# A change to a kernel

A Trainium2 kernel in raw Bass. Each change is traced through the code before it is run; then its result is given, and at the end why.

## The inputs

The reference program's inputs, by name, type and shape:

~~~text
x: float32 [4, 512, 512]
ctx_1024: float32 [4, 512, 256]
L0_attn_Wq: float32 [512, 512]
L0_attn_Wk: float32 [512, 512]
L0_attn_Wv: float32 [512, 512]
L0_attn_Wo: float32 [512, 512]
L0_attn_splat_positions: float32 [16, 8, 32]
L0_attn_splat_directions: float32 [16, 8, 32]
L0_attn_splat_log_scales: float32 [16, 8]
L0_attn_splat_log_amplitudes: float32 [16, 8]
L0_attn_directional_strength: float32 []
L0_attn_gsa_strength: float32 []
L0_xattn_in_proj_w: float32 [512, 256]
L0_xattn_conv_w: float32 [512, 4]
L0_xattn_conv_b: float32 [512]
L0_xattn_x_proj_w: float32 [48, 512]
L0_xattn_dt_proj_w: float32 [512, 16]
L0_xattn_dt_proj_b: float32 [512]
L0_xattn_A_log: float32 [512, 16]
L0_xattn_D: float32 [512]
L0_ffn_w_gate_up: float32 [4096, 512]
L0_ffn_w_proj: float32 [512, 2048]
~~~

## The kernel

This version passes the check below. Parts that the changes do not touch are left out, as marked.

~~~python
from contextlib import ExitStack
import concourse.bass as bass
from concourse import mybir
F32 = mybir.dt.float32
F32R = mybir.dt.float32r
BF16 = mybir.dt.bfloat16
F16 = mybir.dt.float16
ALU = mybir.AluOpType
ACT = mybir.ActivationFunctionType
AX_X = mybir.AxisListType.X
P = 128
B, S, H = 4, 512, 512
NH, D, NS = 16, 32, 8
DM, DI, DS, DR, DC = 256, 512, 16, 16, 4
HID = 4 * H
GS = 64
KT = H // P
KC = DM // P
NG = NH * D // P
HG = P // D
NT = HID // P
NQ = 3 * KT * P // GS
HALVES_EARLY = 9
SCALE = float(D) ** -0.5
LN_EPS = 1e-5
RMS_EPS = 2.0 ** -23
EXP_LN_SET = 6
F_RING = 3
def decoder_layer(nc, x, ctx_in, Wq, Wk, Wv, Wo, pos, dirs, log_scales, log_amps, dir_strength,
                  gsa_strength, in_proj, conv_w, conv_b, x_proj, dt_proj, dt_bias, A_log, D_skip,
                  w_gu, w_proj, out):
    with ExitStack() as stack:
        def sb(name, shape, dt=F32):
            return stack.enter_context(nc.sbuf_tensor(name, shape, dt))
        def sem(name):
            return stack.enter_context(nc.semaphore(name))
        def dram(name, shape, dt=F32):
            return nc.dram_tensor(name, shape, dt, kind="Internal").ap()
# ... lines 39 to 43 left out
        ps = stack.enter_context(nc.psum_tensor("ps", [P, 8, 512], F32))
        W = sb("W", [P, 4, KT, H])
# ... lines 46 to 60 left out
        POSSQ, NPD, NINV, AMP, DIRS, ONEMD, BL, ONEMB = range(8)
        NONEMB, NBL, EPS = 11, 12, 13
        DL = sb("DL", [P, KT, S])
        DU = sb("DU", [P, KT, S])
        YA = sb("YA", [P, KT, S])
        dA = sb("dA", [P, 2, 2, S])
        ST = sb("ST", [P, 2, 2, S])
        BC = sb("BC", [P, 2, 2, S])
        CN = sb("CN", [P, KT, DM])
        XIN = sb("XIN", [P, KT, H])
        X1 = sb("X1", [P, KT, H])
        XA = sb("XA", [P, KT, S])
        V = sb("V", [P, KT, H])
        XHL = V[:, :, :].bitcast(F16).rearrange("p k (z s) -> p z k s", z=2)
        QS = [sb(f"QS{i}", [P, HG, S], F32R) for i in range(2)]
        KS = [sb(f"KS{i}", [P, HG, S], F32R) for i in range(2)]
        HL = QS[1]
        PT = sb("PT", [P, 2, HG, S])
        QKP = PT[:, 1, :, :].bitcast(F32R)
        U = PT[:, 0, :, :]
        XP = PT[:, 1, :, :]
        QAK = sb("QAK", [P, 5, S])
        SG = QAK[:, 0:2, :]
        HT = QAK[:, 2:4, :]
        SQ = QAK[:, 4, :]
        CT = QAK[:, 3:5, :]
        MX = sb("MX", [P, 2, KT, HG])
        BR = sb("BR", [HG, S], F32R)
        RD = sb("RD", [P, S])
        XD = sb("XD", [P, S])
        GU = sb("GU", [P, 2, KT, 2 * P], BF16)
        WP = sb("WP", [P, 2, H], F32R)
        BST = sb("BST", [P, KT, 6])
        MV = sb("MV", [P, KT, 2])
        VE = sb("VE", [P, KT])
        RS = sb("RS", [P, KT])
        KSUM = sb("KSUM", [P, 2])
# ... lines 98 to 105 left out
        s_x, s_fill, s_ev, s_q32, s_hi, s_lo = (sem(n) for n in ("s_x", "s_fill", "s_ev", "s_q32", "s_hi", "s_lo"))
        s_part = [sem(f"s_part{i}") for i in range(2)]
# ... lines 108 to 140 left out
        QW = NQ * GS
# ... lines 142 to 153 left out
        def groups(ap):
            return ap.rearrange("p (g s) -> p g s", s=GS)
        def wide(ap):
            return ap.unsqueeze(2).broadcast_to((P, NQ, GS))
        def since(engine, semaphore, count):
            if type(count) is not int or count > 0:
                engine.wait_ge(semaphore, count)
        block = stack.enter_context(nc.Block())
        def dt_bank(bb, e):
            return ps[:, 4 + e if type(bb) is int and bb == 0 else F_RING, :]
        def half(bb, n, a):
            return 2 * DS * bb + 2 * n + a
        all_halves = [(n, a) for n in range(DS) for a in range(2)]
        early, late = all_halves[:HALVES_EARLY], all_halves[HALVES_EARLY:]
        EARLY_FROM = NT + 1 - HALVES_EARLY
        PROJ_PLACES = (*range(4, 11), 12, 14)
        def tile_halves(t):
            return early[t - EARLY_FROM:t - EARLY_FROM + 1] if t >= EARLY_FROM else []
        def places(first):
            return range(4 * KT) if first else PROJ_PLACES
        def todo(first):
            return early + late if first else late
        def vector_adds(i, first):
            return i < (3 * KT if first else 6)
        def fill_halves(r, first):
            return [todo(first)[places(first).index(r)]] if r in places(first) else []
        def slot_halves(j, first):
            rest = todo(first)[len(places(first)):]
            upto = [len(rest) * share // 14 for share in (0, 3, 6, 9, 12, 14)]
            mine = rest[upto[j]:upto[j + 1]]
            if j == NG:
                return [mine]
            if j < NG - 1:
                third = len(mine) // 3
                return [[], mine[:third], [], mine[third:]]
            return [mine[len(mine) * c // KT:len(mine) * (c + 1) // KT] for c in range(KT)]
        X_CHUNK = [[4, 8, 12, 16, 16]] + [[0, 4, 10, 16, 16]] * (NG - 2)
        X_AHEAD = X_CHUNK[0][0]
        ROWS1 = (2, 3, 0, 1)
        UNITS = ((0, 0), (1, 0), (0, 1), (1, 1), (2, 0), (3, 0), (2, 1), (3, 1))
        FILL_BANKS = (0, 2, 1, 0, 2, 1, 0, 1, 6, 7, 0, 1, 6, 7, 6, 7)
        GU_USES = NT // 2
        @block.sync
        def _(sp):
            def load_small():
                n = 0
                for dst, src in (
                    (in_nat, in_proj.rearrange("(e p) d -> p e d", p=P)),
# ... lines 202 to 218 left out
            def load_x(b):
                since(sp, s_r1, KT * b)
                sp.dma_start(XIN[:, :, :], x[b].rearrange("(r p) c -> p r c", p=P)).then_inc(s_x, 16)
            def load_ctx(bb):
                since(sp, s_ct, KC * bb)
                sp.dma_start(CN[:, :, :], ctx_in[bb].rearrange("(r p) c -> p r c", p=P)).then_inc(s_cn, 16)
            def load_bc(bb, n):
                if type(bb) is not int or bb > 0 or n >= 2:
                    sp.wait_ge(s_prod, half(bb, n - 2, 1) + 1)
                sp.wait_ge(s_bcw, 16 * bb + 16)
                rows = bc_rows[bb].rearrange("(z n) s -> z n s", z=2)[:, n, :]
                sp.dma_start(BC[:, n % 2, :, :], rows.partition_broadcast(P)).then_inc(s_bc[n % 2], 16)
            def store_bc(bb):
                sp.wait_ge(s_xdc, bb + 1)
                sp.dma_start(bc_rows[bb], XD[DR:DR + 2 * DS, :]).then_inc(s_bcw, 16)
            def load_stack(b, j):
                i = j % 2
                if j >= 2:
                    sp.wait_ge(s_s, 2 * KT * NG * b + 2 * KT * (j - 1))
                else:
                    sp.wait_ge(s_part[j], 32 * KT * b + 64)
                for r, (zq, zk) in enumerate(((0, 0), (0, 1), (1, 0))):
                    for z, dst, part in ((0, QS[i], zq), (1, KS[i], zk)):
                        src = qk_parts[b, z, part, P * j:P * j + P, :].rearrange("(h p) s -> p h s", p=D)
                        sp.dma_start(dst[D * r:D * r + D, :, :].bitcast(F32), src).then_inc(s_stack[i], 16)
            def load_next_bc(b, halves):
                for n, a in halves:
                    if a == 0 and n + 1 < DS:
                        load_bc(b, n + 1)
            def attention_phase(b, last=False):
# ... lines 249 to 253 left out
                for u, (j, z) in enumerate(UNITS):
                    sp.wait_ge(s_hi, 2 * NG * b + u + 1)
                    sp.dma_start(qk_parts[b, z, 0, P * j:P * j + P, :], QKP[:, u % 2, :].bitcast(F32)).then_inc(s_part[u % 2], 16)
                    sp.wait_ge(s_lo, 2 * NG * b + u + 1)
                    sp.dma_start(qk_parts[b, z, 1, P * j:P * j + P, :], QKP[:, 2 + u % 2, :].bitcast(F32)).then_inc(s_part[u % 2], 16)
                    if u in (2, 3):
                        load_stack(b, j)
# ... lines 261 to 286 left out
            def load_weights(t, a):
                since(sp, s_wb, t - 1)
                w = wt[a].rearrange("p (m k c) -> p m k c", m=3, k=KT)
                for m in range(2):
                    sp.dma_start(wt[a][:, m * H:(m + 1) * H], w_gu[bass.ds(t * P + m * HID, P), :]).then_inc(s_wt[a], 16)
                sp.dma_start(w[:, 2, :, :], w_proj.rearrange("(k p) c -> p k c", p=P)[:, :, bass.ds(t * P, P)]).then_inc(s_wt[a], 16)
            def store_weights(t):
                sp.wait_ge(s_wev, 2 * t + 1)
                sp.dma_start(gu_tiles[t], GUo[:, :]).then_inc(s_wst[0], 16)
                sp.wait_ge(s_wev, 2 * t + 2)
                sp.dma_start(proj_tiles[t], WPo.bitcast(F32)).then_inc(s_wst[1], 16)
# ... lines 298 to 307 left out
            def weight_pair(i, last):
                for a in range(2):
                    t = 2 * i + a
                    if not last:
                        load_weights(t + 2, a)
                    if type(t) is not int or t > 0:
                        store_weights(t - 1)
# ... lines 315 to 334 left out
            sp.wait_ge(s_out, 16 * KT * B)
        @block.gpsimd
        def _(pool):
            def dBu(bb, n, a):
                g = half(bb, n, a)
                pool.wait_ge(s_du, bb + 1)
                pool.wait_ge(s_bc[n % 2], 16 * (DS // 2) * bb + 16 * (n // 2 + 1))
                if type(bb) is not int or bb > 0 or n > 0:
                    pool.wait_ge(s_yacc, g - 1)
                nc.gpsimd.tensor_tensor(ST[:, a, :, :], DU[:, 2 * a:2 * a + 2, :],
                                        BC[:, n % 2, 0:1, :].broadcast_to((P, 2, S)), ALU.mult).then_inc(s_dBu, 1)
            def rstd(b, k):
                for i, r in enumerate(ROWS1 if k == 0 else range(KT)):
                    pool.wait_ge(s_ve, 3 * KT * b + KT * k + i + 1)
                    nc.gpsimd.tensor_tensor(RS[:, r:r + 1], VE[:, r:r + 1], mhalf[:, r:r + 1], ALU.pow).then_inc(s_rs, 1)
            def add_y(bb, n, a):
                g = half(bb, n, a)
                pool.wait_ge(s_prod, g + 1)
                if type(bb) is not int or g > 0:
                    pool.wait_ge(s_yacc, g)
                if n == 0 and a == 0:
                    pool.wait_ge(s_ya, KT * (bb + 1))
                ya = YA[:, 2 * a:2 * a + 2, :]
                nc.gpsimd.tensor_tensor(ya, ya, ST[:, a, :, :], ALU.add).then_inc(s_yacc, 1)
            def attention_phase(b):
                first = type(b) is int and b == 0
                halves = todo(first)
                def half_step(n, a):
                    i = halves.index((n, a))
                    dBu(b, n, a)
                    if i > 0 and not vector_adds(i - 1, first):
                        add_y(b, *halves[i - 1])
                for r in range(4 * KT):
                    u = r - 2 * KT
                    if u >= 0:
                        pool.wait_ge(s_hi, 2 * NG * b + u + 1)
                        if u >= 2:
                            pool.wait_ge(s_part[u % 2], 32 * KT * b + 32 * (u // 2))
                        nc.gpsimd.tensor_tensor(QKP[:, 2 + u % 2, :], PT[:, 0, u % 2, :], QKP[:, u % 2, :].bitcast(F32),
                                                ALU.subtract).then_inc(s_lo, 1)
                    for n, a in fill_halves(r, first):
                        half_step(n, a)
                for z in range(2):
                    pool.wait_ge(s_dist, 2 * b + z + 1)
                    pool.wait_ge(s_pj2, 2 * b + z + 1)
                    nc.gpsimd.tensor_tensor(X1[:, 2 * z + 1, :], X1[:, 2 * z, :], X1[:, 2 * z + 1, :], ALU.subtract).then_inc(s_perp, 1)
                for j in range(NG + 1):
                    for chunk in slot_halves(j, first):
                        for n, a in chunk:
                            half_step(n, a)
                add_y(b, *halves[-1])
                rstd(b, 0)
            def ffn_phase(b, last):
                rstd(b, 1)
                for t in range(NT):
                    if not last:
                        for n, a in tile_halves(t):
                            dBu(b + 1, n, a)
                    pool.wait_ge(s_h, NT * b + t + 1)
                    if t > 0:
                        pool.wait_ge(s_acc, NT * b + t)
                    dst = RD[:, :] if t == 0 else SQ
                    nc.gpsimd.tensor_tensor(dst, HT[:, t % 2, :], HT[:, t % 2, :], ALU.mult).then_inc(s_sq, 1)
                    pool.wait_ge(s_sq, NT * b + t + 1)
                    if t == 0:
                        pool.sem_inc(s_acc, 1)
                    else:
                        nc.gpsimd.tensor_tensor(RD[:, :], RD[:, :], SQ, ALU.add).then_inc(s_acc, 1)
                if not last:
                    for n, a in tile_halves(NT):
                        dBu(b + 1, n, a)
                pool.wait_ge(s_ms, b + 1)
                nc.gpsimd.tensor_tensor(RS[:, :], VE[:, :], mhalf[:, :], ALU.pow).then_inc(s_inv, 1)
                rstd(b, 2)
            made = [0]
            def link(ins):
                made[0] += 1
                ins.then_inc(s_pool, 1)
                pool.wait_ge(s_pool, made[0])
            for buf in (xpT[:, :, :], dtT[:, :], ident[:, :], ones_bd[:, :], pos_bd[:, :, :], dir_bd[:, :, :]):
                link(nc.gpsimd.memset(buf, 0.0))
# ... lines 416 to 426 left out
            nc.gpsimd.affine_select(out=head_mask[:, :, :], in_=head_mask[:, :, :], compare_op=ALU.is_ge, fill=0.0,
                                    base=NS - 1, pattern=[[NS, NH], [0, D]], channel_multiplier=-1).then_inc(s_const, 1)
            nc.gpsimd.tensor_copy(identb[:, :], ident[:, :]).then_inc(s_const, 1)
            def weight_pair(i, last):
                for a in range(2):
                    t = 2 * i + a
                    pool.wait_ge(s_qc, 7 * t + 7)
                    nc.gpsimd.tensor_tensor(wq_[a], wb[a], wq_[a], ALU.add).then_inc(s_qr, 1)
            for i in range(3):
                weight_pair(i, False)
# ... lines 437 to 449 left out
        def _(act):
            def exp_dA(bb, n, a):
                g = half(bb, n, a)
                act.wait_ge(s_dl, bb + 1)
                if type(bb) is not int or bb > 0 or n > 0:
                    act.wait_ge(s_scan, g - 1)
                for e in range(2):
                    last = nc.scalar.activation(dA[:, a, e, 1:S], DL[:, 2 * a + e, 1:S], ACT.Exp,
                                                scale=Aneg[:, 2 * a + e, n:n + 1])
                last.then_inc(s_dA, 1)
            def prep_context(bb):
                for k in range(KC):
                    act.wait_ge(s_ct, KC * bb + k + 1)
                    nc.scalar.copy(CT[:, k, :], ps[:, 4 + k, :]).then_inc(s_ctc, 1)
            def prep_in(bb, e):
                act.wait_ge(s_ip, KT * bb + e + 1)
                bank = ps[:, 4 + (2 + e) % 4, :]
                nc.scalar.copy(XP[:, e, :], bank).then_inc(s_xp, 1)
                nc.scalar.activation(U[:, e, :], bank, ACT.Identity, bias=chan[:, 0, e:e + 1],
                                     scale=convw[:, e, DC - 1:DC]).then_inc(s_xp, 1)
            def prep_u(bb, e):
                act.wait_ge(s_cv, 3 * KT * bb + 3 * (e + 1))
                nc.scalar.activation(U[:, e, :], U[:, e, :], ACT.Silu).then_inc(s_u, 1)
            def prep_xd(bb):
                act.wait_ge(s_xd, bb + 1)
                since(act, s_bcw, 16 * bb)
                nc.scalar.copy(XD[:, :], ps[:, F_RING, :]).then_inc(s_xdc, 1)
            def prep_abs(bb, e):
                act.wait_ge(s_dt, KT * bb + e + 1)
                if e == 0 and (type(bb) is not int or bb > 0):
                    since(act, s_dA, 2 * DS * bb)
                nc.scalar.activation(DL[:, e, :], dt_bank(bb, e), ACT.Abs, bias=chan[:, 1, e:e + 1]).then_inc(s_abs, 1)
            def softplus_exp(bb):
                act.wait_ge(s_abs, KT * bb + KT)
                nc.scalar.activation(DL[:, :, :], DL[:, :, :], ACT.Exp, scale=-1.0).then_inc(s_spe, 1)
            def softplus_ln(bb):
                act.wait_ge(s_spe, bb + 1)
                nc.scalar.activation(DL[:, :, :], DL[:, :, :], ACT.Ln, bias=1.0).then_inc(s_ln, 1)
            def prep_skip(bb, e):
                act.wait_ge(s_u, KT * bb + e + 1)
                nc.scalar.activation(YA[:, e, :], U[:, e, :], ACT.Copy, scale=chan[:, 2, e:e + 1]).then_inc(s_ya, 1)
            def bias_row(b, j):
                act.wait_ge(s_tm, NG * b + j + 1)
                since(act, s_brd, 16 * NG * b + 16 * j)
                nc.scalar.mul(BR[:, :], ps[0:HG, 0, :], -1.0).then_inc(s_br, 1)
                act.wait_ge(s_br, NG * b + j + 1)
                act.dma_start(QS[j % 2][3 * D:3 * D + 1, :, :].bitcast(F32), BR[:, :].bitcast(F32)).then_inc(s_brd, 16)
            def splat_exps(b):
                for z in range(2):
                    act.wait_ge(s_perp, 2 * b + z + 1)
                    nc.scalar.activation(X1[:, 2 * z, :], X1[:, 2 * z, :], ACT.Exp, scale=par[:, NINV:NINV + 1])
                    nc.scalar.activation(X1[:, 2 * z + 1, :], X1[:, 2 * z + 1, :], ACT.Exp,
                                         scale=par[:, NINV:NINV + 1]).then_inc(s_gexp, 1)
            def load_exp_ln():
                nc.scalar.add_instruction(mybir.InstLoadActFuncSet(
                    name=nc.get_next_instruction_name(), act_func_set_id=EXP_LN_SET))
            def inverse_start(b, j):
                act.wait_ge(s_pv, KT * NG * b + KT * (j + 1))
                nc.scalar.activation(RD[:, :], ps[:, 7, :], ACT.Ln).then_inc(s_lnd, 1)
                act.wait_ge(s_lnd, NG * b + j + 1)
                nc.scalar.activation(RD[:, :], RD[:, :], ACT.Exp, scale=-1.0).then_inc(s_rd, 1)
            def x_transposed(b):
                for r in range(KT):
                    act.wait_ge(s_fill, 4 * KT * b + r + 1)
                    nc.scalar.copy(XA[:, r, :], ps[:, FILL_BANKS[r], :]).then_inc(s_ev, 1)
            def attention_phase(b):
# ... lines 516 to 523 left out
                for u in range(2 * NG):
                    bank = ps[:, FILL_BANKS[2 * KT + u], :]
                    act.wait_ge(s_fill, 4 * KT * b + 2 * KT + u + 1)
                    if u >= 2:
                        act.wait_ge(s_gsa, NG * b + u // 2)
                        act.wait_ge(s_lo, 2 * NG * b + u - 1)
                    nc.scalar.copy(PT[:, 0, u % 2, :], bank)
                    nc.scalar.square(PT[:, 0, 2 + u % 2, :], bank).then_inc(s_q32, 1)
                    if u >= 2:
                        act.wait_ge(s_part[u % 2], 32 * KT * b + 32 * (u // 2))
                    nc.scalar.copy(QKP[:, u % 2, :], bank).then_inc(s_hi, 1)
                    for n, a in fill_halves(2 * KT + u, first):
                        exp_dA(b, n, a)
                bias_row(b, 0)
                for z in range(2):
                    act.wait_ge(s_gsa, NG * (b + 1))
# ... lines 540 to 542 left out
                    nc.scalar.activation(X1[:, 2 * z + 1, :], ps[:, 3 + 2 * z, :], ACT.Square,
                                         bias=par[:, NPD:NPD + 1]).then_inc(s_pj2, 1)
                for j in range(NG):
                    halves = slot_halves(j, first)
                    if j > 0:
                        inverse_start(b, j - 1)
                    for kt in range(KT):
                        for n, a in halves[kt]:
                            exp_dA(b, n, a)
                        for p in range(2):
                            s = 2 * (KT * j + kt) + p
                            act.wait_ge(s_s, 2 * KT * NG * b + s + 1)
                            if KT * j + kt >= 2:
                                act.wait_ge(s_pv, KT * NG * b + KT * j + kt - 1)
                            elif kt == 0:
                                act.wait_ge(s_lo, 2 * NG * (b + 1))
                            else:
                                act.wait_ge(s_part[0], 32 * KT * (b + 1))
                                act.wait_ge(s_part[1], 32 * KT * (b + 1))
                            nc.scalar.activation(PT[:, kt % 2, 2 * p:2 * p + 2, :], ps[:, 2 + 2 * p:4 + 2 * p, :],
                                                 ACT.Exp, scale=SCALE).then_inc(s_exp, 1)
                        if j == 0 and kt == 0:
                            splat_exps(b)
                        if j == NG - 1 and kt == 0:
                            act.wait_ge(s_den, b + 1)
                            nc.scalar.activation(X1[:, 2, :], ps[:, 0, :], ACT.Ln, bias=par[:, EPS:EPS + 1]).then_inc(s_lnden, 1)
                            act.wait_ge(s_lnden, b + 1)
                            nc.scalar.activation(X1[:, 2, :], X1[:, 2, :], ACT.Exp, scale=-1.0).then_inc(s_rden, 1)
                            act.wait_ge(s_kat, b + 1)
                            nc.scalar.copy(QAK[:, 2, :], ps[:, 1, :]).then_inc(s_ka, 1)
                        if j + 1 < NG and kt == KT - 1:
                            bias_row(b, j + 1)
                inverse_start(b, NG - 1)
                for n, a in slot_halves(NG, first)[0]:
                    exp_dA(b, n, a)
            def ffn_phase(b, last):
                if not last:
                    prep_context(b + 1)
                for i, r in enumerate(ROWS1):
                    act.wait_ge(s_lnx, 3 * KT * b + i + 1)
                    nc.scalar.activation(V[:, r, :], X1[:, r, :], ACT.Silu).then_inc(s_z, 1)
# ... lines 584 to 640 left out
            def round_weights(t, a, pair):
                act.wait_ge(s_wt[a], 48 * pair + 48)
                since(act, s_qr, t - 1)
                nc.scalar.copy(wb[a], wt[a]).then_inc(s_wb, 1)
                act.wait_ge(s_wb, t + 1)
                nc.scalar.activation(wab[a], wb[a], ACT.Abs)
                nc.scalar.sign(wsg[a], wb[a]).then_inc(s_wabs, 1)
            def weights_out(t, a):
                act.wait_ge(s_wtr, t + 1)
                since(act, s_wst[0], 16 * t)
                src = ps[:, a, :].bitcast(BF16).rearrange("p (m k c) -> p k m c", m=2, k=KT)
                nc.scalar.copy(GUo[:, :].rearrange("p (k m c) -> p k m c", m=2, k=KT), src).then_inc(s_wev, 1)
                since(act, s_wst[1], 16 * t)
                nc.scalar.copy(WPo, ps[:, 2, :].bitcast(BF16)[:, 0:H]).then_inc(s_wev, 1)
            def weight_pair(i, last):
                for a in range(2):
                    t = 2 * i + a
                    if a == 0 or not last:
                        round_weights(t + 1, 1 - a, i + a)
                    if type(t) is not int or t > 0:
                        weights_out(t - 1, 1 - a)
# ... lines 662 to 693 left out
        def _(dve):
            def scan_half(bb, n, a):
                g = half(bb, n, a)
                st = ST[:, a, :, :]
                flat = st.rearrange("p e s -> p (e s)")
                dve.wait_ge(s_dA, g + 1)
                dve.wait_ge(s_dBu, g + 1)
                nc.vector.tensor_tensor_scan(flat, dA[:, a, :, :].rearrange("p e s -> p (e s)"), flat, 0.0,
                                             ALU.mult, ALU.add).then_inc(s_scan, 1)
                dve.wait_ge(s_scan, g + 1)
                nc.vector.tensor_tensor(st, st, BC[:, n % 2, 1:2, :].broadcast_to((P, 2, S)), ALU.mult).then_inc(s_prod, 1)
            def add_y(bb, n, a):
                g = half(bb, n, a)
                st = ST[:, a, :, :]
                dve.wait_ge(s_prod, g + 1)
                if n == 0 and a == 0:
                    dve.wait_ge(s_ya, KT * (bb + 1))
                ya = YA[:, 2 * a:2 * a + 2, :]
                nc.vector.tensor_tensor(ya, ya, st, ALU.add).then_inc(s_yacc, 1)
            def conv(bb, e):
                for k in range(DC - 2, -1, -1):
                    s = DC - 1 - k
                    n = 3 * KT * bb + 3 * e + s - 1
                    dve.wait_ge(s_xp, 2 * KT * bb + 2 * (e + 1))
                    since(dve, s_cv, n)
                    nc.vector.scalar_tensor_tensor(out=U[:, e, s:S], in0=XP[:, e, 0:S - s], scalar=convw[:, e, k:k + 1],
                                                   in1=U[:, e, s:S], op0=ALU.mult, op1=ALU.add).then_inc(s_cv, 1)
            def relu_dt(bb, e):
                dve.wait_ge(s_abs, KT * bb + e + 1)
                nc.vector.tensor_scalar(DU[:, e, :], dt_bank(bb, e), chan[:, 1, e:e + 1], 0.0, ALU.add, ALU.max).then_inc(s_rel, 1)
            def softplus_end(bb):
                dve.wait_ge(s_ln, bb + 1)
                dve.wait_ge(s_rel, KT * bb + KT)
                nc.vector.tensor_tensor(DL[:, :, :], DL[:, :, :], DU[:, :, :], ALU.add).then_inc(s_dl, 1)
                dve.wait_ge(s_dl, bb + 1)
                dve.wait_ge(s_u, KT * bb + KT)
                nc.vector.tensor_tensor(DU[:, :, :], DL[:, :, :], U, ALU.mult).then_inc(s_du, 1)
            def layernorm(b, k, add, split=None):
                base = 3 * KT * b + KT * k
                rows = ROWS1 if k == 0 else range(KT)
                for i in range(KT + 1):
# ... lines 735 to 744 left out
                    if i > 0:
                        r = rows[i - 1]
                        dve.wait_ge(s_rs, base + i)
                        nc.vector.tensor_scalar(X1[:, r, :], X1[:, r, :], MV[:, r, 0:1], RS[:, r:r + 1],
                                                ALU.subtract, ALU.mult).then_inc(s_lnx, 1)
                    if i > 1 and split:
                        split(i - 2)
            def max_tiles(b, j, lo, hi):
                for i in range(lo, hi):
                    n = 16 * j + i
                    h, qt = i // KT, i % KT
                    dve.wait_ge(s_xs, 16 * NG * b + n + 1)
                    nc.vector.tensor_reduce(MX[:, j % 2, qt, h:h + 1], ps[:, n % 2, :], AX_X, ALU.max).then_inc(s_mx, 1)
            def normalise(b, j):
                dr, vr = X1[:, 0, :], X1[:, 1, :]
                dve.wait_ge(s_rd, NG * b + j + 1)
                nc.vector.tensor_tensor(dr, ps[:, 7, :], RD[:, :], ALU.mult)
                nc.vector.scalar_tensor_tensor(out=vr, in0=ps[:, 6, :], scalar=par[:, NONEMB:NONEMB + 1],
                                               in1=RD[:, :], op0=ALU.mult, op1=ALU.mult).then_inc(s_nrm, 1)
                dve.wait_ge(s_nrm, NG * b + j + 1)
                nc.vector.scalar_tensor_tensor(out=XA[:, j, :], in0=dr, scalar=2.0, in1=vr,
                                               op0=ALU.subtract, op1=ALU.mult).then_inc(s_wrd, 1)
            def splat_affinities(b):
                for z in range(2):
                    dve.wait_ge(s_gexp, 2 * b + z + 1)
                    nc.vector.tensor_scalar(X1[:, 2 * z + 1, :], X1[:, 2 * z + 1, :], 1.0, par[:, DIRS:DIRS + 1],
                                            ALU.min, ALU.mult).then_inc(s_gdir, 1)
                for z in range(2):
                    dve.wait_ge(s_gdir, 2 * b + z + 1)
                    nc.vector.scalar_tensor_tensor(out=QAK[:, z, :], in0=X1[:, 2 * z, :], scalar=par[:, ONEMD:ONEMD + 1],
                                                   in1=X1[:, 2 * z + 1, :], op0=ALU.mult, op1=ALU.add).then_inc(s_aff, 1)
            def splat_weights(b):
                dve.wait_ge(s_aff, 2 * b + 2)
                nc.vector.reduce_sum(KSUM[:, 0:1], QAK[:, 1, :], AX_X).then_inc(s_kvm, 1)
                dve.wait_ge(s_kvm, 4 * b + 1)
                nc.vector.tensor_scalar(KSUM[:, 1:2], KSUM[:, 0:1], par[:, AMP:AMP + 1], None, ALU.mult).then_inc(s_kvm, 1)
                dve.wait_ge(s_kvm, 4 * b + 2)
                nc.vector.tensor_scalar(QAK[:, 4, 0:P].rearrange("p (h n) -> p h n", n=NS), head_mask[:, :, 0:NS],
                                        KSUM[:, 1:2], None, ALU.mult).then_inc(s_kvm, 1)
            def splat_normalise(b):
                dr = X1[:, 3, :]
                dve.wait_ge(s_rden, b + 1)
                nc.vector.scalar_tensor_tensor(out=dr, in0=ps[:, 0, :], scalar=par[:, EPS:EPS + 1], in1=X1[:, 2, :],
                                               op0=ALU.add, op1=ALU.mult)
                nc.vector.tensor_tensor(X1[:, 2, :], QAK[:, 0, :], X1[:, 2, :], ALU.mult).then_inc(s_qr0, 1)
                dve.wait_ge(s_qr0, 2 * b + 1)
                nc.vector.scalar_tensor_tensor(out=QAK[:, 0, :], in0=dr, scalar=2.0, in1=X1[:, 2, :],
                                               op0=ALU.subtract, op1=ALU.mult).then_inc(s_qr0, 1)
            def splat_kv(b):
                mask = head_mask[:, :, :].rearrange("p h d -> p (h d)")
                dve.wait_ge(s_kv, b + 1)
                nc.vector.scalar_tensor_tensor(out=QAK[:, 3, :], in0=ps[:, 1, :], scalar=par[:, AMP:AMP + 1], in1=mask,
                                               op0=ALU.mult, op1=ALU.mult).then_inc(s_kvm, 1)
            def add_splat(b, j):
                dve.wait_ge(s_wrd, NG * b + j + 1)
                dve.wait_ge(s_num, NG * b + j + 1)
                nc.vector.scalar_tensor_tensor(out=XA[:, j, :], in0=ps[:, j % 2, :], scalar=par[:, NBL:NBL + 1],
                                               in1=XA[:, j, :], op0=ALU.mult, op1=ALU.add).then_inc(s_at, 1)
            def attention_phase(b):
                first = type(b) is int and b == 0
                def fill_half(r):
                    for n, a in fill_halves(r, first):
                        scan_half(b, n, a)
                        if vector_adds(todo(first).index((n, a)), first):
                            add_y(b, n, a)
                for r in range(2 * KT):
                    fill_half(r)
                for u in range(2 * NG):
                    if u >= NG:
                        max_tiles(b, 0, 4 * (u - NG), 4 * (u - NG) + 4)
                    fill_half(2 * KT + u)
                max_tiles(b, 1, 0, X_AHEAD)
                for j in range(NG):
                    halves = slot_halves(j, first)
                    for c in range(KT):
                        if j + 1 < NG:
                            max_tiles(b, j + 1, X_CHUNK[j][c], X_CHUNK[j][c + 1])
                        if j > 0 and c == 0:
                            normalise(b, j - 1)
# ... lines 824 to 841 left out
                def add(r):
                    dve.wait_ge(s_op, KT * b + ROWS1.index(r) + 1)
                    nc.vector.tensor_tensor(X1[:, r, :], ps[:, r, :], XIN[:, r, :], ALU.add).then_inc(s_r1, 1)
                layernorm(b, 0, add)
            def ffn_phase(b, last):
# ... lines 847 to 850 left out
                def add_y_rows(r):
                    dve.wait_ge(s_yt, KT * b + r + 1)
                    nc.vector.tensor_tensor(X1[:, r, :], ps[:, r, :], X1[:, r, :], ALU.add).then_inc(s_r2, 1)
                def low_part(r):
                    rows = slice(r * P, (r + 1) * P)
                    dve.wait_ge(s_xh, KT * b + r + 1)
                    nc.vector.tensor_tensor(XHL[:, 1, :, rows], ps[:, r, :].rearrange("p (k c) -> p k c", k=KT),
                                            XHL[:, 0, :, rows], ALU.subtract).then_inc(s_xl, 1)
                layernorm(b, 1, add_y_rows, low_part)
                low_part(KT - 1)
# ... lines 861 to 863 left out
                for t in range(NT + 1):
                    if t > 0:
                        dve.wait_ge(s_hh, NT * b + t)
                        nc.vector.tensor_tensor(HL[:, 2 + (t - 1) % 2, :], HT[:, (t - 1) % 2, :],
                                                HL[:, (t - 1) % 2, :].bitcast(F32), ALU.subtract).then_inc(s_hl, 1)
                    if t < NT:
                        dve.wait_ge(s_sg, NT * b + t + 1)
# ... lines 871 to 892 left out
                def add_ffn(r):
                    nc.vector.scalar_tensor_tensor(out=X1[:, r, :], in0=ps[:, 4 + r, :], scalar=RS[:, r:r + 1],
                                                   in1=X1[:, r, :], op0=ALU.mult, op1=ALU.add).then_inc(s_r3, 1)
                layernorm(b, 2, add_ffn)
            chain = [0]
            def link(ins):
                chain[0] += 1
                ins.then_inc(s_setup, 1)
                dve.wait_ge(s_setup, chain[0])
# ... lines 902 to 948 left out
            def weight_pair(i, last):
                for a in range(2):
# ... lines 951 to 967 left out
                    dve.wait_ge(s_qc, n + 6)
                    nc.vector.tensor_tensor(wq_[a], wq_[a], wb[a], ALU.subtract).then_inc(s_qc, 1)
            weight_pair(0, False)
            for e in range(KT):
# ... lines 972 to 989 left out
        def _(pe):
            mm = nc.tensor.matmul
            def prep_context(bb):
                pe.wait_ge(s_cn, 16 * bb + 16)
                for k in range(KC):
                    for r in range(KT):
                        last = nc.tensor.transpose(ps[:, 4 + k, r * P:(r + 1) * P], CN[:, r, k * P:(k + 1) * P], ident[:, :])
                    last.then_inc(s_ct, 1)
            def prep_in(bb, e):
                if e == 0:
                    pe.wait_ge(s_ctc, KC * bb + KC)
                for k in range(KC):
                    last = mm(ps[:, 4 + (2 + e) % 4, :], inT[:, k, e * P:(e + 1) * P], CT[:, k, :],
                              start=(k == 0), stop=(k == KC - 1))
                last.then_inc(s_ip, 1)
            def prep_xd(bb):
                pe.wait_ge(s_u, KT * bb + KT)
                for e in range(KT):
                    last = mm(ps[:, F_RING, :], xpT[:, e, :], U[:, e, :], start=(e == 0), stop=(e == KT - 1))
                last.then_inc(s_xd, 1)
            def prep_dt(bb, e):
                pe.wait_ge(s_xdc, bb + 1)
                if type(bb) is not int or bb > 0:
                    pe.wait_ge(s_abs, KT * bb + e)
                    pe.wait_ge(s_rel, KT * bb + e)
                mm(dt_bank(bb, e), dtT[:, e * P:(e + 1) * P], XD[:, :], start=True, stop=True).then_inc(s_dt, 1)
            def max_scores(b, j, lo, hi):
                i = j % 2
                if lo == 0 and hi > 0:
                    pe.wait_ge(s_stack[i], 96 * (2 * b + j // 2 + 1))
                if lo == 0 and j == 0:
                    pe.wait_ge(s_hi, 2 * NG * b + 4)
                for m in range(lo, hi):
                    n = 16 * j + m
                    h, qt = m // KT, m % KT
                    if n >= 2:
                        pe.wait_ge(s_mx, 16 * NG * b + n - 1)
                    if j > 0 and m == 0:
                        since(pe, s_br, NG * b + j)
                    mm(ps[:, n % 2, :], QS[i][0:3 * D, h, qt * P:(qt + 1) * P], KS[i][0:3 * D, h, :],
                       start=True, stop=True).then_inc(s_xs, 1)
            def transpose_max(b, j):
                pe.wait_ge(s_mx, 16 * NG * b + 16 * (j + 1))
                for qt in range(KT):
                    last = nc.tensor.transpose(ps[0:HG, 0, qt * P:(qt + 1) * P], MX[:, j % 2, qt, :], ident[:, :])
                last.then_inc(s_tm, 1)
            def values(b, j, kt, bank):
                if bank == 6:
                    pe.wait_ge(s_exp, 2 * KT * NG * b + 2 * (KT * j + kt) + 2)
                    if kt == 0:
                        since(pe, s_nrm, NG * b + j)
                for h in range(HG):
                    w = V[:, kt, (HG * j + h) * D:(HG * j + h + 1) * D] if bank == 6 else ones[:, :]
                    last = mm(ps[D * h:D * h + D, bank, :], w, PT[:, kt % 2, h, :], start=(kt == 0), stop=(kt == KT - 1),
                              tile_position=(0, D * h))
                if bank == 7:
                    last.then_inc(s_pv, 1)
            def splat_products(b, pair):
                pe.wait_ge(s_q32, 2 * NG * b + 2 * pair + 2)
                for step in range(3):
                    for u in (2 * pair, 2 * pair + 1):
                        j, z = UNITS[u]
                        rows = slice(D * j, D * j + D)
                        tile = dict(tile_position=(0, D * j))
                        q32, sq = PT[:, 0, u % 2, :], PT[:, 0, 2 + u % 2, :]
                        if step == 0:
                            mm(ps[rows, 2 + 2 * z, :], ones_bd[:, :], sq, start=True, stop=False, **tile)
                        if step == 1:
                            mm(ps[rows, 2 + 2 * z, :], pos_bd[:, j, :], q32, start=False, stop=True, **tile)
                        if step == 2:
                            last = mm(ps[rows, 3 + 2 * z, :], dir_bd[:, j, :], q32, start=True, stop=True, **tile)
                last.then_inc(s_gsa, 1)
            def bank_free(b, r):
                before = [q for q in range(r) if FILL_BANKS[q] == FILL_BANKS[r]]
                if before and before[-1] < 2 * KT:
                    pe.wait_ge(s_ev, 2 * KT * b + before[-1] + 1)
                elif before:
                    pe.wait_ge(s_hi, 2 * NG * b + before[-1] - 2 * KT + 1)
            def x_transposed(b):
                pe.wait_ge(s_x, 16 * b + 16)
                for r in range(KT):
                    if r < 2:
                        since(pe, s_sg, NT * b)
                    else:
                        since(pe, s_h, NT * b)
                    bank_free(b, r)
                    for k in range(KT):
                        last = nc.tensor.transpose(ps[:, FILL_BANKS[r], k * P:(k + 1) * P],
                                                   XIN[:, k, r * P:(r + 1) * P], ident[:, :])
                    last.then_inc(s_fill, 1)
            def attention_phase(b, last_batch=False):
                for r in range(KT, 4 * KT):
                    bank = ps[:, FILL_BANKS[r], :]
                    if r == 2 * KT:
                        since(pe, s_r3, KT * b)
                    bank_free(b, r)
                    if r == KT:
                        pe.wait_ge(s_ev, 2 * KT * b + KT)
                    for k in range(KT):
                        if r < 2 * KT:
                            t = r - KT
                            last = mm(bank, XA[:, k, t * P:(t + 1) * P], W[:, 2, k, :], start=(k == 0), stop=(k == KT - 1))
                        else:
                            j, z = UNITS[r - 2 * KT]
                            last = mm(bank, W[:, z, k, j * P:(j + 1) * P], XA[:, k, :], start=(k == 0), stop=(k == KT - 1))
                    last.then_inc(s_fill, 1)
                    tile = 4 * (r - 3 * KT)
                    if r >= 3 * KT:
                        max_scores(b, 0, tile, tile + 2)
                    if r >= 2 * KT + 2 and r % 2 == 0:
                        splat_products(b, (r - 2 * KT) // 2 - 1)
                    if r >= 3 * KT:
                        max_scores(b, 0, tile + 2, tile + 4)
                transpose_max(b, 0)
                splat_products(b, NG - 1)
                max_scores(b, 1, 0, X_AHEAD)
                for j in range(NG):
                    i = j % 2
                    for kt in range(KT):
                        tiles = X_CHUNK[j][kt:kt + 2] if j + 1 < NG else (0, 0)
                        cuts = [min(tiles[0] + n, tiles[1]) for n in (0, 2, 4, 6)] + [tiles[1]]
                        for p in range(2):
                            s = 2 * (KT * j + kt) + p
                            if s < 2:
                                pe.wait_ge(s_dist, 2 * (b + 1))
                                pe.wait_ge(s_pj2, 2 * (b + 1))
                            else:
                                pe.wait_ge(s_exp, 2 * KT * NG * b + s - 1)
                            if kt == 0:
                                pe.wait_ge(s_brd, 16 * NG * b + 16 * (j + 1))
                            for h in (2 * p, 2 * p + 1):
                                last = mm(ps[:, 2 + h, :], KS[i][0:3 * D + 1, h, kt * P:(kt + 1) * P],
                                          QS[i][0:3 * D + 1, h, :], start=True, stop=True)
                            last.then_inc(s_s, 1)
                            max_scores(b, j + 1, cuts[p], cuts[p + 1])
                        if j == NG - 1 and kt == 0:
                            pe.wait_ge(s_br, NG * (b + 1))
                            pe.wait_ge(s_kvm, 4 * b + 3)
                            mm(ps[:, 0, :], QAK[:, 4, 0:P], QAK[:, 0, :], start=True, stop=True).then_inc(s_den, 1)
                            for k in range(KT):
                                last = nc.tensor.transpose(ps[:, 1, k * P:(k + 1) * P], QAK[:, 1, k * P:(k + 1) * P], ident[:, :])
                            last.then_inc(s_kat, 1)
                        if j == NG - 1 and kt == 1:
                            pe.wait_ge(s_ka, b + 1)
                            for k in range(KT):
                                last = mm(ps[:, 1, :], QAK[:, 2, k * P:(k + 1) * P], V[:, k, :], start=(k == 0), stop=(k == KT - 1))
                            last.then_inc(s_kv, 1)
                        if j + 1 < NG and kt == KT - 1:
                            transpose_max(b, j + 1)
                        for p in range(2):
                            if kt > 0:
                                values(b, j, kt - 1, 6 + p)
                            max_scores(b, j + 1, cuts[2 + p], cuts[3 + p])
                        if j == NG - 1 and kt >= 2:
                            pe.wait_ge(s_kvm, 4 * b + 4)
                            pe.wait_ge(s_qr0, 2 * b + 2)
                            for g in (2 * kt - 4, 2 * kt - 3):
                                if g >= 2:
                                    pe.wait_ge(s_at, NG * b + g - 1)
                                mm(ps[:, g % 2, :], QAK[:, 3, g * P:(g + 1) * P], QAK[:, 0, :], start=True, stop=True).then_inc(s_num, 1)
                    for bank in (6, 7):
                        values(b, j, KT - 1, bank)
                def out_products(r, groups_of_heads):
                    for j in groups_of_heads:
                        last = mm(ps[:, r, :], XA[:, j, r * P:(r + 1) * P], W[:, 3, j, :], start=(j == 0), stop=(j == NG - 1))
                    return last
# ... lines 1156 to 1161 left out
                for r in ROWS1:
                    out_products(r, (NG - 1,) if r in ROWS1[:2] else range(NG)).then_inc(s_op, 1)
            def down(b, t):
                pe.wait_ge(s_hl, NT * b + t + 1)
                pe.wait_ge(s_wp[t % 2], 16 * GU_USES * b + 16 * (t // 2 + 1))
                for r in range(KT):
                    for z in range(2):
                        last = mm(ps[:, 4 + r, :], HL[:, 2 * z + t % 2, r * P:(r + 1) * P], WP[:, t % 2, :],
                                  start=(t == 0 and z == 0), stop=(t == NT - 1 and z == 1))
                last.then_inc(s_dn, 1)
# ... lines 1172 to 1272 left out
N_PAR = 14
SETUP_MAX, SETUP_AMP, SETUP_NORM, SETUP_SPLAT = 2, 5, 9, 32
_INS = ['x', 'ctx_1024', 'L0_attn_Wq', 'L0_attn_Wk', 'L0_attn_Wv', 'L0_attn_Wo', 'L0_attn_splat_positions',
# ... lines 1276 to 1279 left out
def kernel(**inputs):
# ... lines 1281 to 1285 left out
    for name in _INS:
        a = _np.ascontiguousarray(inputs[name])
        arrays[f"in_{name}_dram"] = a
        args.append(nc.dram_tensor(f"in_{name}_dram", a.shape, mybir.dt.from_np(a.dtype), kind="ExternalInput").ap())
    args.append(nc.dram_tensor("out_0_dram", (B, S, H), F32, kind="ExternalOutput").ap())
# ... lines 1291 to 1294 left out
~~~

## The check

Each version is built for the chip and then run in the instruction-level simulator with its race detector on. The run must end, and the outputs must be finite and agree with the reference within bounds. A version can fail by a data race, a semaphore race, a deadlock, NaN or inf, wrong values, a read of memory that it has not written, or a refusal by the build. The simulator fills memory that was never written with NaN and refuses most reads of bytes that still belong to an earlier tile.

## Change 1, to the kernel above

~~~diff
--- before.py
+++ after.py
@@ -166,7 +166,7 @@
         all_halves = [(n, a) for n in range(DS) for a in range(2)]
         early, late = all_halves[:HALVES_EARLY], all_halves[HALVES_EARLY:]
         EARLY_FROM = NT + 1 - HALVES_EARLY
-        PROJ_PLACES = (*range(4, 11), 12, 14)
+        PROJ_PLACES = (*range(4, 13), 14)
         def tile_halves(t):
             return early[t - EARLY_FROM:t - EARLY_FROM + 1] if t >= EARLY_FROM else []
         def places(first):
@@ -189,6 +189,7 @@
             return [mine[len(mine) * c // KT:len(mine) * (c + 1) // KT] for c in range(KT)]
         X_CHUNK = [[4, 8, 12, 16, 16]] + [[0, 4, 10, 16, 16]] * (NG - 2)
         X_AHEAD = X_CHUNK[0][0]
+        X_FIRST = [0, 0, 5, 10, 16]
         ROWS1 = (2, 3, 0, 1)
         UNITS = ((0, 0), (1, 0), (0, 1), (1, 1), (2, 0), (3, 0), (2, 1), (3, 1))
         FILL_BANKS = (0, 2, 1, 0, 2, 1, 0, 1, 6, 7, 0, 1, 6, 7, 6, 7)
@@ -364,16 +365,19 @@
                     dBu(b, n, a)
                     if i > 0 and not vector_adds(i - 1, first):
                         add_y(b, *halves[i - 1])
+                def low_part(u):
+                    pool.wait_ge(s_hi, 2 * NG * b + u + 1)
+                    if u >= 2:
+                        pool.wait_ge(s_part[u % 2], 32 * KT * b + 32 * (u // 2))
+                    nc.gpsimd.tensor_tensor(QKP[:, 2 + u % 2, :], PT[:, 0, u % 2, :], QKP[:, u % 2, :].bitcast(F32),
+                                            ALU.subtract).then_inc(s_lo, 1)
                 for r in range(4 * KT):
-                    u = r - 2 * KT
-                    if u >= 0:
-                        pool.wait_ge(s_hi, 2 * NG * b + u + 1)
-                        if u >= 2:
-                            pool.wait_ge(s_part[u % 2], 32 * KT * b + 32 * (u // 2))
-                        nc.gpsimd.tensor_tensor(QKP[:, 2 + u % 2, :], PT[:, 0, u % 2, :], QKP[:, u % 2, :].bitcast(F32),
-                                                ALU.subtract).then_inc(s_lo, 1)
+                    if 2 * KT <= r < 3 * KT:
+                        low_part(r - 2 * KT)
                     for n, a in fill_halves(r, first):
                         half_step(n, a)
+                    if r >= 3 * KT:
+                        low_part(r - 2 * KT)
                 for z in range(2):
                     pool.wait_ge(s_dist, 2 * b + z + 1)
                     pool.wait_ge(s_pj2, 2 * b + z + 1)
@@ -549,6 +553,8 @@
                     for kt in range(KT):
                         for n, a in halves[kt]:
                             exp_dA(b, n, a)
+                        if j + 1 < NG and kt == KT - 1:
+                            bias_row(b, j + 1)
                         for p in range(2):
                             s = 2 * (KT * j + kt) + p
                             act.wait_ge(s_s, 2 * KT * NG * b + s + 1)
@@ -570,8 +576,6 @@
                             nc.scalar.activation(X1[:, 2, :], X1[:, 2, :], ACT.Exp, scale=-1.0).then_inc(s_rden, 1)
                             act.wait_ge(s_kat, b + 1)
                             nc.scalar.copy(QAK[:, 2, :], ps[:, 1, :]).then_inc(s_ka, 1)
-                        if j + 1 < NG and kt == KT - 1:
-                            bias_row(b, j + 1)
                 inverse_start(b, NG - 1)
                 for n, a in slot_halves(NG, first)[0]:
                     exp_dA(b, n, a)
@@ -811,7 +815,7 @@
                     fill_half(r)
                 for u in range(2 * NG):
                     if u >= NG:
-                        max_tiles(b, 0, 4 * (u - NG), 4 * (u - NG) + 4)
+                        max_tiles(b, 0, X_FIRST[u - NG], X_FIRST[u - NG + 1])
                     fill_half(2 * KT + u)
                 max_tiles(b, 1, 0, X_AHEAD)
                 for j in range(NG):
@@ -1017,7 +1021,7 @@
                 i = j % 2
                 if lo == 0 and hi > 0:
                     pe.wait_ge(s_stack[i], 96 * (2 * b + j // 2 + 1))
-                if lo == 0 and j == 0:
+                if lo == 0 and hi > 0 and j == 0:
                     pe.wait_ge(s_hi, 2 * NG * b + 4)
                 for m in range(lo, hi):
                     n = 16 * j + m
@@ -1085,7 +1089,11 @@
                     bank_free(b, r)
                     if r == KT:
                         pe.wait_ge(s_ev, 2 * KT * b + KT)
+                    lo, hi = X_FIRST[r - 3 * KT:r - 3 * KT + 2] if r >= 3 * KT else (0, 0)
+                    cuts = [min(lo + n, hi) for n in (0, 2, 4)] + [hi]
                     for k in range(KT):
+                        if k == KT // 2:
+                            max_scores(b, 0, cuts[0], cuts[1])
                         if r < 2 * KT:
                             t = r - KT
                             last = mm(bank, XA[:, k, t * P:(t + 1) * P], W[:, 2, k, :], start=(k == 0), stop=(k == KT - 1))
@@ -1093,13 +1101,10 @@
                             j, z = UNITS[r - 2 * KT]
                             last = mm(bank, W[:, z, k, j * P:(j + 1) * P], XA[:, k, :], start=(k == 0), stop=(k == KT - 1))
                     last.then_inc(s_fill, 1)
-                    tile = 4 * (r - 3 * KT)
-                    if r >= 3 * KT:
-                        max_scores(b, 0, tile, tile + 2)
+                    max_scores(b, 0, cuts[1], cuts[2])
                     if r >= 2 * KT + 2 and r % 2 == 0:
                         splat_products(b, (r - 2 * KT) // 2 - 1)
-                    if r >= 3 * KT:
-                        max_scores(b, 0, tile + 2, tile + 4)
+                    max_scores(b, 0, cuts[2], cuts[3])
                 transpose_max(b, 0)
                 splat_products(b, NG - 1)
                 max_scores(b, 1, 0, X_AHEAD)
@@ -1134,12 +1139,12 @@
                             for k in range(KT):
                                 last = mm(ps[:, 1, :], QAK[:, 2, k * P:(k + 1) * P], V[:, k, :], start=(k == 0), stop=(k == KT - 1))
                             last.then_inc(s_kv, 1)
-                        if j + 1 < NG and kt == KT - 1:
-                            transpose_max(b, j + 1)
                         for p in range(2):
                             if kt > 0:
                                 values(b, j, kt - 1, 6 + p)
                             max_scores(b, j + 1, cuts[2 + p], cuts[3 + p])
+                        if j + 1 < NG and kt == KT - 2:
+                            transpose_max(b, j + 1)
                         if j == NG - 1 and kt >= 2:
                             pe.wait_ge(s_kvm, 4 * b + 4)
                             pe.wait_ge(s_qr0, 2 * b + 2)
~~~

### Trace

Step 1. Hunks in order.
- `PROJ_PLACES` goes from 9 places (4..10, 12, 14) to 10 (4..12, 14). It feeds `fill_halves` and `slot_halves` for later batches.
- `X_FIRST = [0, 0, 5, 10, 16]` is new.
- Pool: `low_part(u)` is factored out. For r>=12 it runs after `half_step`. It touches QKP, PT, `s_lo`, `s_hi`, `s_part`.
- ACT: `bias_row(b, j+1)` moves ahead of the exps of kt=3 (bank 0, BR, `s_tm`, `s_br`, `s_brd`).
- DVE: the first max tiles follow `X_FIRST` (`s_mx`).
- PE: the `s_hi` guard gains `hi > 0`.
- PE: scores of group 0 are cut by `X_FIRST`, one piece at k=2 inside the fill group.
- PE: `transpose_max(b, j+1)` moves from the middle of kt=3 to the end of kt=2.

Step 2. Half distribution for later batches. `late` has 23 halves, so rest = 13 and upto = [0, 2, 5, 8, 11, 13]. Before, rest was 14 with [0, 3, 6, 9, 12, 14]. In late indices, slot 0 had 9..11 and now has 10, 11; slot 1 starts at 12 in both. One half, index 9 = (9,0), has moved from slot 0 to place 14, and earlier ones shift: place 11 gets (8,0), place 12 gets (8,1). Slot 0 has len 2, third = 0, giving [[], [], [], both]; no half is lost. Batch 0 uses `range(16)` and is unaltered.

Step 3. Does BC arrive? `load_next_bc` loads n+1 at the place of (n,0). BC9 belongs to (8,0), place 11, and is read by `dBu` at place 14. BC8 belongs to (7,0), place 9, and is read at 11. The calls inside the SP attention phase are partly left out and are not guessed at. The printed helpers take the halves as an argument, and the load of BC10 at (9,0) waits for `s_prod` of (8,1), which place 12 makes.

Step 4. Score ranges. At r=12 (lo,hi)=(0,0); at 13 (0,5), cuts [0,2,4,5]; at 14 (5,10), cuts [5,7,9,10]; at 15 `X_FIRST[3:5]` = (10,16), cuts [10,12,14,16]. DVE at u=4..7 takes (0,0), (0,5), (5,10), (10,16). Both engines cover 0..15 once. For r<12 all cuts are 0 and the calls are empty. The later `cuts` in the j loop is reassigned before use.

Step 5. Is the bank guard lost at the first score? The call (0,2) at r=13 has lo=0 and hi=2, so it waits for `s_stack[0]` at 96*(2b+1) (six DMAs of 16) and for `s_hi` at 8b+4. Fills using bank 0 or 1 last are r=10 and r=11, u=2 and u=3, whose last ACT reads raise `s_hi` to 3 and 4. The guard still stands before the first write.

Step 6. Scores in the middle of a fill group. Fill r=13 accumulates in bank 7, 14 in 6, 15 in 7; scores write banks 0 and 1. The Trainium skill's PSUM page says a `first_mm` clears bits only in its own bank and quadrants, so the open group in 6 or 7 keeps its bits.

Step 7. Could the score placed before `s_fill` close a cycle? At r=13 the scores 0,1 need `s_hi` 4 and the stack, which SP issues at u=2 and whose waits are `s_part[0]` at 64, `s_hi` 3 and `s_lo` 3; none needs fill 13.
Scores 2,3,4 need `s_mx` 1,2,3. DVE gets there after place 12, needing `exp_dA` of place 12 (ACT after u=4) and `dBu` (Pool r=12). ACT u=4 needs fill 12, `s_gsa` 2 (splat pair 1 at PE r=12) and `s_lo` 3. All precede.
At r=14, k=2: scores 5,6 need `s_mx` 4,5, given by DVE tiles 0..4. Scores 7,8 come before splat pair 2 and need `s_mx` 6,7, so DVE must pass place 13. That needs ACT after u=5, which needs fill 13, `s_gsa` 2, `s_lo` 4 and `s_part[1]` at 64. It does not need pair 2.
At r=15: scores 10,11 need `s_mx` 9,10, tiles 0..9, available from DVE's r=14 trip. ACT u=7 needs `s_fill` 16, raised after those. Tiles 10.. follow DVE place 14, which needs ACT u=6: `s_gsa` 3 (pair 2, r=14), `s_lo` 5. No cycle.

Step 8. Pool order, batch 0. At r=12: `dBu` 12 needs `s_yacc` 11 (DVE adds); add 11 is DVE's; `low_part(4)` then needs `s_hi` 5, `s_part[0]` 64. At r=13: `dBu` 13 needs 12 adds, all DVE's; `add_y` 12 needs `s_prod` 13, from DVE place 12, ahead of its first tiles. `low_part(5)` gives `s_lo` 6, wanted by ACT u=7 and SP u=5. At r=14: `add_y` 13 needs DVE place 13, which follows tiles 0..4 and ACT u=5; `low_part(6)` is wanted only by SP u=6 and ACT's later `s_lo` wait. At r=15: `add_y` 14 needs DVE place 14, after tiles 5..9. BC7 for `dBu` 14 belongs to place 12, waiting on `s_prod` of place 11.

Later batches: r=12 is index 8, whose `add_y` 7 needs DVE place 11, after ACT u=3; r=14 is index 9, `add_y` 8 needs place 12. Both precede.

Step 9. Are the operands of `low_part` safe when it runs later? ACT overwrites PT[:,0,u%2] at u+2 only after `s_lo` 8b+(u+2)-1 = 8b+u+1, which is this very low part. It overwrites QKP[:,u%2] later still, on its own in-order queue and behind `s_part`. Pool overwrites QKP[:,2+u%2] after `s_part` counts both DMAs of u-2. The exps into PT keep `act.wait_ge(s_lo, 2 * NG * (b + 1))`. `s_yacc` steps stay in order through `pool.wait_ge(s_yacc, g)`.

Step 10. `transpose_max(b, j+1)` at the end of kt=2. Have all 16 scores been issued? For j=0 kt=2 covers 12..16, for j=1,2 10..16, and both p loops precede. It waits for `s_mx` at 64b+16(j+2), so DVE has finished reading bank 0. At kt=3 the tiles are (16,16), so nothing rewrites bank 0. The next writer is `max_scores(b, j+2, 0, ..)` with `s_br` at 4b+j+2, exactly what `bias_row(j+1)` raises; for j=NG-2 it is the den product behind `s_br` at 4(b+1).

Step 11. `bias_row` before ACT's kt=3 exps. It waits for `s_tm`, raised by PE at the end of kt=2. PE there needs `s_exp` for kt=0,1 only, plus DVE tiles up to c=2. DVE's earlier work needs ACT chunks kt<=2. Some DVE lines of this loop are left out. The printed producers for `splat_affinities` come from ACT at j=0, kt=0, already behind. PE's kt=3 scores need `s_exp` s-1, with p=0 needing the first exp of kt=2 and p=1 the second, both issued ahead of `bias_row`. ACT's kt=3 exps need `s_pv` for value kt=1, issued before the transpose. No cycle.

Step 12. The DMA into row 96 of QS[(j+1)%2] is earlier now. For j >= 1 its former readers are score products of j-1. ACT has already waited for `s_s` of group j, kt=2, and the Trainium skill's tensor engine page says matmuls complete in program order. Max scores read rows 0:96 only. BR is guarded by `since(act, s_brd, ...)`, and PE reads row 96 after `s_brd` 16(j+2). In the old place the s_s wait covered kt=3; group j uses the other buffer, so that wait is not missed.

Step 13. Weighing. No fault follows from the printed lines. The riskiest new access is the transpose into bank 0 one kt earlier with ACT's earlier read; the waits on `s_mx` 16(j+2), `s_tm` and `s_br` close it. The remaining doubt lies in SP lines left out, should their BC loads be ordered against the old places. The forecast is a pass.

Verdict before the run: it passes the check (chance of passing: 87 in 100).

### Result

The version passed the check.

## Why change 1 passed

A near version deadlocked:

~~~text
DeadlockException: Deadlock detected!
simulate(): machine quiescent with 15 timeline(s) still parked — deadlock:
  Core 0: ACT waits for PE, PE waits for ACT.
  The program has branches, so an instruction said to be still to come may never run.
  Core 0: ACT is stuck at I-2523 (TensorCopy, kernel.py:525): s_fill (Sem120) is 4 and must be >= 5. PE I-7177 (Matmult, kernel.py:1099) would add 1, but comes 1 instruction after I-7176, where PE is stuck; 43 more instructions would add to it.
[cut]
~~~

From that version to this one:

~~~diff
--- before.py
+++ after.py
@@ -1022,5 +1022,5 @@
                 if lo == 0 and hi > 0:
                     pe.wait_ge(s_stack[i], 96 * (2 * b + j // 2 + 1))
-                if lo == 0 and j == 0:
+                if lo == 0 and hi > 0 and j == 0:
                     pe.wait_ge(s_hi, 2 * NG * b + 4)
                 for m in range(lo, hi):
~~~

The easiest place to break is the set of calls that issue no score. PE now calls `max_scores(b, 0, cuts[0], cuts[1])` at `k == KT // 2` of every fill group from `r = KT`. With `else (0, 0)` all cuts are 0 for r = 4 to 11, and `X_FIRST[0:2]` makes them 0 at r = 12. The line that keeps such a call free of the wait for `s_hi` is `if lo == 0 and hi > 0 and j == 0:`.

The near version had `if lo == 0 and j == 0:`. In batch 0 at r = 4, PE then waits for `s_hi` to reach 4 before its third matmul. ACT raises `s_hi` only in the later u loop, after evacuating the fills. The message fits: `s_fill` is 4, from the four increments of `x_transposed` (one per row of four transposes); ACT needs 5; and the matmul that adds it comes one instruction after the one where PE is stuck, which is k = 3 after k = 2. The message names no semaphore for PE's side; `s_hi` follows from the differing line.

Before the change, group 0 was called only for r >= 12 and first with (0, 2), so the unguarded wait met ACT's evacuation at a point where it could be satisfied. In the passing version the first real piece comes at r = 13, and the wait for `s_hi` at 8b+4 still protects banks 0 and 1. The deciding rule is in the code: a wait in a helper, outside its loop and with no guard such as `hi > 0`, executes even when its range is empty.

On a chip. No chip run of this version is shown, and a pass in the simulator leaves that open.

The trace in hindsight. The forecast was right. The closest steps are 4 and 5. Step 4 found that "all cuts are 0 and the calls are empty" for r < 12, and step 5 found the `s_hi` wait kept at (0, 2). Neither asked what an empty call would wait for, so the purpose of `hi > 0` was missed.

The shares [0, 2, 5, 8, 11, 13], the score cuts, the counts of `s_mx`, `s_gsa`, `s_lo` and `s_part`, and the transpose and `bias_row` order all hold. Step 13 ranked the earlier transpose as riskiest; the near run shows the empty calls as a demonstrated danger.

Steps 3 and 11 rested partly on left-out SP and DVE lines. The pass settles those doubts for the simulated run only.

To carry over. When a helper that waits on a semaphore is newly called with empty ranges or inside an earlier group, check that each wait is skipped for an empty range, and that its producer does not depend on the instruction that the wait now precedes.
